# A change to a kernel

A Trainium2 kernel in Tile. Each change is traced through the code before it is run; then its result is given, and at the end why.

## The inputs

The reference program's inputs, by name, type and shape:

~~~text
x: float32 [8, 128, 512]
ctx_4096: float32 [8, 128, 512]
mask_BxSxS2_bk0: bool [8, 128, 128]
L0_xattn_position_bias: float32 [32, 128, 128]
L0_xattn_ln_weight: float32 [512]
L0_xattn_w_q: float32 [4096, 512]
L0_xattn_w_k: float32 [4096, 512]
L0_xattn_w_v: float32 [4096, 512]
L0_xattn_w_out: float32 [512, 4096]
L0_ffn_Wg: float32 [1376, 512]
L0_ffn_Wu: float32 [1376, 512]
L0_ffn_Wd: float32 [512, 1376]
L0_ffn_ag: float32 [1376]
L0_ffn_au: float32 [1376]
L0_ffn_ad: float32 [512]
~~~

## The kernel

This version passes the check below.

~~~python
import itertools
from contextlib import ExitStack
import concourse.bass as bass
import concourse.tile as tile
from concourse import mybir
from concourse.masks import make_identity
from concourse._compat import with_exitstack
F32 = mybir.dt.float32
U8 = mybir.dt.uint8
AF = mybir.ActivationFunctionType
ALU = mybir.AluOpType
AX = mybir.AxisListType
PSUM = bass.MemoryType.PSUM
P = 128
BS = 32
EPS = 1e-5
MASKED = 3.0e38
FLOOR = -1.0e38
TINY = 1.0e-30
@with_exitstack
def xattn_ffn_kernel(
    ctx: ExitStack,
    tc: tile.TileContext,
    x: bass.AP,
    ctxT: bass.AP,
    mask: bass.AP,
    pbias: bass.AP,
    lnw: bass.AP,
    wqT: bass.AP,
    wkT: bass.AP,
    wvT: bass.AP,
    woT: bass.AP,
    wgT: bass.AP,
    wuT: bass.AP,
    wdT: bass.AP,
    ag: bass.AP,
    au: bass.AP,
    ad: bass.AP,
    out: bass.AP,
):
    nc = tc.nc
    B, S, D = x.shape
    H = pbias.shape[0]
    INTER = wgT.shape[1]
    T = B * S
    DC = D // P
    GH = 4
    NG = H // GH
    GW = GH * P
    TH = T // 512
    NI = (INTER + P - 1) // P
    assert S == P and D == 512 and T == 1024
    HC = DC // 2
    HW = GW // 2
    ADD, SUB = ALU.add, ALU.subtract
    def pools(stack):
        def pool(name, bufs=1, **kw):
            return stack.enter_context(tc.tile_pool(name=name, bufs=bufs, **kw))
        return pool
    pool = pools(ctx)
    const = pool("const")
    dram = pool("dram", space=bass.MemoryType.DRAM)
    acts = pool("acts", 18, reuse_waits="tile")
    work = pool("work", 2, side="right", reuse_waits="tile")
    small = pool("small", 4, side="right", reuse_waits="tile")
    proj, rows, attn = ExitStack(), ExitStack(), ExitStack()
    toks = pools(proj)("toks", reuse_waits="tile")
    spool = pools(proj)("spool", 2, reuse_waits="tile")
    wpool = pools(proj)("wpool", 3, reuse_waits="tile")
    hpool = pools(rows)("hpool", side="right", reuse_waits="tile")
    ps_mm, ps_tp, ps = (pools(attn)(f"ps{n}", 2, space=PSUM) for n in ("mm", "tp", "at"))
    def load_w(name, src):
        t = wpool.tile([P, DC, GW], F32, tag="w", name=name)
        nc.sync.dma_start(t, src.rearrange("(c p) n -> p c n", p=P))
        return t
    def load_kv(g):
        cols = bass.ts(g, GW)
        return load_w(f"wk{g}", wkT[:, cols]), load_w(f"wv{g}", wvT[:, cols])
    def load_q(g):
        return load_w(f"wq{g}", wqT[:, bass.ts(g, GW)])
    ctx_sb = toks.tile([P, DC + 3, T], F32, tag="ctx", name="ctx_sb")
    wk0 = wpool.tile([P, DC, GW], F32, tag="w", name="wk0")
    wv0 = wpool.tile([P, DC, GW], F32, tag="w", name="wv0")
    def load_part(eng, t, src, fh, cols):
        eng.dma_start(
            t[:, bass.ts(fh, HC), cols],
            src[bass.ts(fh, D // 2), cols].rearrange("(c p) n -> p c n", p=P),
        )
    lo, hi = slice(0, HW), slice(HW, GW)
    for c in (2, 3):
        nc.scalar.dma_start(wk0[:, c, lo], wkT[bass.ts(c, P), lo])
        nc.sync.dma_start(ctx_sb[:, c, :512], ctxT[bass.ts(c, P), :512])
    load_part(nc.scalar, wk0, wkT, 0, lo)
    load_part(nc.sync, ctx_sb, ctxT, 0, slice(0, 512))
    for fh in (1, 0):
        load_part(nc.scalar, wv0, wvT, fh, lo)
        load_part(nc.sync, ctx_sb, ctxT, fh, slice(512, T))
        load_part(nc.scalar, wk0, wkT, fh, hi)
    for fh in (1, 0):
        load_part(nc.scalar, wv0, wvT, fh, hi)
    kv_w = {0: (wk0, wv0)}
    x_in = [acts.tile([P, 2, D], F32, tag="a", name=f"x_{i}") for i in range(B // 2)]
    for b in range(B):
        nc.sync.dma_start(x_in[b // 2][:, b % 2, :], x[b])
    q_w = {0: load_q(0)}
    lnw_sb = const.tile([P, DC], F32, name="lnw_sb")
    nc.gpsimd.dma_start(lnw_sb, lnw.rearrange("(c p) -> p c", p=P))
    mask_u8 = work.tile([P, B, S], U8, tag="tt", name="mask_u8")
    nc.gpsimd.dma_start(mask_u8, mask.rearrange("b q k -> q b k"))
    ident = const.tile([P, P], F32, name="ident")
    make_identity(nc, ident)
    mneg = const.tile([P, B, S], F32, name="mneg")
    nc.vector.tensor_scalar(mneg, mask_u8, 1.0, MASKED, ALU.subtract, ALU.mult)
    ag_sb = const.tile([P, NI], F32, name="ag_sb")
    au_sb = const.tile([P, NI], F32, name="au_sb")
    ad_sb = const.tile([P, D], F32, name="ad_sb")
    def rstd_of(dst, src, scale):
        nc.vector.tensor_scalar(dst, src, scale, EPS, ALU.mult, ALU.add)
        nc.scalar.activation(dst, dst, AF.Sqrt)
        nc.vector.reciprocal(dst, dst)
    def moments(mv, b, st, src):
        nc.vector.bn_stats(st, src)
        nc.vector.bn_aggr(mv[:, b, :], st)
    def transposed(y, tp):
        for c in range(DC):
            nc.tensor.transpose(tp[:, c, :], y[:, bass.ts(c, P)], ident)
        return tp
    hT = hpool.tile([P, DC + 3, T], F32, tag="hT", name="hT")
    mv1 = const.tile([P, B, 2], F32, name="mv1")
    rs1 = const.tile([P, B], F32, name="rs1")
    def norm1(b):
        st = small.tile([P, nc.vector.BN_STATS_DIM], F32, tag="st", name=f"st_{b}")
        xb = x_in[b // 2][:, b % 2, :]
        moments(mv1, b, st, xb)
        rs = rs1[:, b : b + 1]
        rstd_of(rs, mv1[:, b, 1:2], 1.0)
        y = work.tile([P, D], F32, tag="s", name=f"y_{b}", bufs=3)
        nc.vector.tensor_scalar(
            y, xb, mv1[:, b, 0:1], rs, ALU.subtract, ALU.mult
        )
        sq = work.tile([P, D], F32, tag="aT", name=f"sq_{b}")
        ss = small.tile([P, 1], F32, tag="ss", name=f"ss_{b}")
        nc.scalar.activation(sq, y, AF.Square, accum_out=ss)
        rr = small.tile([P, 1], F32, tag="rr", name=f"rr_{b}")
        rstd_of(rr, ss, 1.0 / D)
        hn = work.tile([P, D], F32, tag="pT", name=f"hn_{b}", bufs=4)
        nc.scalar.activation(hn, y, AF.Copy, scale=rr)
        return b, hn
    def norm1_T(b, hn):
        tp = transposed(hn, ps_tp.tile([P, DC, P], F32, tag="pt", name="tp"))
        nc.vector.tensor_tensor(
            hT[:, :DC, bass.ts(b, S)], tp, lnw_sb.unsqueeze(2).to_broadcast([P, DC, P]), ALU.mult
        )
    def sums_a(eng, a11, a12, a21, a22, s1, s2, s4):
        eng.tensor_tensor(s1, a21, a22, ADD)
        eng.tensor_tensor(s2, s1, a11, SUB)
        eng.tensor_tensor(a21, a11, a21, SUB)
        eng.tensor_tensor(s4, a12, s2, SUB)
        return {1: a11, 2: a12, 3: s4, 4: a22, 5: s1, 6: s2, 7: a21}
    def sums_b(eng, b11, b12, b21, b22, t1, t2, t4, eng3=None):
        eng.tensor_tensor(t1, b12, b11, SUB)
        eng.tensor_tensor(t2, b22, t1, SUB)
        (eng3 or eng).tensor_tensor(b12, b22, b12, SUB)
        eng.tensor_tensor(t4, b21, t2, SUB)
        return {1: b11, 2: b21, 3: b22, 4: t4, 5: t1, 6: t2, 7: b12}
    def combine_rows(name, w):
        a11, a12 = w[:, :HC, :HW], w[:, HC:, :HW]
        a21, a22 = w[:, :HC, HW:], w[:, HC:, HW:]
        s = spool.tile([P, 3, HC, HW], F32, tag="S", name=f"S_{name}")
        s1, s2, s4 = s[:, 0], s[:, 1], s[:, 2]
        return sums_a(nc.gpsimd, a11, a12, a21, a22, s1, s2, s4)
    def combine_tokens(src):
        b11, b12 = src[:, :HC, :512], src[:, :HC, 512:]
        b21, b22 = src[:, HC:DC, :512], src[:, HC:DC, 512:]
        t1, t2, t4 = (
            src[:, DC + i, :].rearrange("p (c n) -> p c n", c=HC) for i in range(3)
        )
        return sums_b(nc.vector, b11, b12, b21, b22, t1, t2, t4, nc.gpsimd)
    def seven(name, tiles, product, part, pool, tag="mm"):
        def bank(i):
            return [
                pool.tile([P, 512], F32, tag=tag, name=f"mm_{name}_{i}_{t}") for t in tiles
            ]
        m = bank(2)
        for t in tiles:
            product(2, t, m[t], True)
            nc.scalar.copy(part(1, 1, t), m[t])
            yield
        m = bank(1)
        for t in tiles:
            product(1, t, m[t], True)
            nc.vector.tensor_tensor(part(1, 1, t), part(1, 1, t), m[t], ADD)
            yield
        for i, r, c in ((6, 1, 2), (7, 2, 2), (4, 2, 1)):
            for t in tiles:
                product(i, t, m[t], False)
                nc.scalar.copy(part(r, c, t), m[t])
                yield
        m = bank(5)
        for i, r, c in ((5, 2, 2), (3, 1, 2)):
            for t in tiles:
                product(i, t, m[t], i == 5)
                nc.vector.tensor_tensor(part(r, c, t), part(r, c, t), m[t], ADD)
                yield
    def project_T(name, w, src, heads):
        for j in range(GH):
            heads.append(acts.tile([P, T], F32, tag="a", name=f"{name}_{j}"))
        def product(i, t, out, first):
            for c in range(HC):
                nc.tensor.matmul(
                    out, w[i][:, c, bass.ts(t, P)], src[i][:, c, :],
                    start=(first and c == 0), stop=(c == HC - 1), skip_group_check=True,
                )
        def part(r, c, t):
            return heads[2 * (r - 1) + t][:, bass.ts(c - 1, 512)]
        yield from seven(name, range(2), product, part, ps_mm)
    def project_V(name, w, src, pairs, *banks):
        for i in range(B // 2):
            pairs.append(acts.tile([P, 2, GW], F32, tag="a", name=f"{name}_{i}"))
        def product(i, t, out, first):
            for k in range(2):
                for c in range(HC):
                    nc.tensor.matmul(
                        out[:, bass.ts(k, HW)],
                        src[i][:, c, bass.ts(2 * t + k, S)], w[i][:, c, :],
                        start=(first and k == 0 and c == 0), stop=(c == HC - 1),
                        skip_group_check=True,
                    )
        def part(r, c, t):
            return pairs[2 * (c - 1) + t][:, :, bass.ts(r - 1, HW)]
        yield from seven(name, range(2), product, part, *banks)
    def probabilities(g, b, qT, kT, pb):
        cols = bass.ts(b, S)
        n = f"{g}_{b}"
        s = work.tile([P, GH, S], F32, tag="s", name=f"s_{n}", bufs=3)
        nc.gpsimd.tensor_tensor(
            s, pb, mneg[:, b : b + 1, :].to_broadcast([P, GH, S]), ALU.add
        )
        sc = ps.tile([P, GH, S], F32, tag="sc", name=f"sc_{n}")
        for j in range(GH):
            nc.tensor.matmul(
                sc[:, j, :], qT[:, j, bass.ts(b % 2, S)], kT[j][:, cols], start=True, stop=True
            )
        nc.vector.tensor_tensor(s, sc, s, ALU.add)
        mx = small.tile([P, GH], F32, tag="mx", name=f"mx_{n}")
        nc.vector.tensor_reduce(mx, s, AX.X, ALU.max)
        nmx = small.tile([P, GH], F32, tag="nmx", name=f"nmx_{n}")
        nc.vector.tensor_scalar(nmx, mx, FLOOR, -1.0, ALU.max, ALU.mult)
        sm = small.tile([P, GH], F32, tag="sm", name=f"sm_{n}")
        for j in range(GH):
            nc.scalar.activation(
                s[:, j, :], s[:, j, :], AF.Exp,
                bias=nmx[:, j : j + 1], accum_out=sm[:, j : j + 1],
            )
        ri = small.tile([P, GH], F32, tag="ri", name=f"ri_{n}")
        nc.vector.tensor_scalar_max(ri, sm, TINY)
        nc.vector.reciprocal(ri, ri)
        nc.vector.tensor_tensor(
            s, s, ri.unsqueeze(2).to_broadcast([P, GH, S]), ALU.mult
        )
        return s
    turned = [
        dram.tile([4, BS, 4, GH * BS], F32, tag=f"turned{n}", name=f"turned_{n}")
        for n in range(4)
    ]
    turns = itertools.cycle(turned)
    def transpose_p(g, b, p):
        n = f"{g}_{b}"
        tt = work.tile([P, 4, GH, BS], F32, tag="tt", name=f"tt_{n}")
        nc.vector.transpose(tt, p.rearrange("q h (j r) -> q j h r", r=BS))
        d = next(turns)
        nc.sync.dma_start(
            d.rearrange("i c j n -> (i c) (j n)"), tt.rearrange("p j h c -> p (j h c)")
        )
        pT = work.tile([P, 4, GH, BS], F32, tag="pT", name=f"pT_{n}", bufs=4)
        for j in range(4):
            nc.sync.dma_start(
                pT[bass.ts(j, BS)].rearrange("r i h c -> r i (h c)"),
                d[:, :, j, :].rearrange("i r n -> r i n"),
            )
        return pT
    att = [
        [dram.tile([P, 2, GH, S], F32, name=f"att_{g}_{i}") for i in range(B // 2)]
        for g in range(NG)
    ]
    def attend(g, b, pT, v):
        n = f"{g}_{b}"
        av = ps.tile([P, GH, S], F32, tag="av", name=f"av_{n}")
        for j in range(GH):
            nc.tensor.matmul(
                av[:, j, :], v[b // 2][:, b % 2, bass.ts(j, P)], pT[:, :, j, :],
                start=True, stop=True,
            )
        aT = work.tile([P, GH, S], F32, tag="aT", name=f"aT_{n}")
        nc.scalar.copy(aT, av)
        nc.sync.dma_start(att[g][b // 2][:, b % 2], aT)
    pend = []
    def advance(lag):
        while len(pend) > lag:
            attend(*pend.pop(0))
    def kv(g, out):
        wk, wv = kv_w.pop(g)
        kT, v = [], []
        out[g] = kT, v
        keys = project_T(f"k{g}", combine_rows(f"k{g}", wk), ctx_t, kT)
        if g:
            yield from keys
            yield from project_V(f"v{g}", combine_rows(f"v{g}", wv), ctx_t, v, ps_mm)
        else:
            yield from itertools.islice(keys, 4)
            values = project_V(f"v{g}", combine_rows(f"v{g}", wv), ctx_t, v, ps, "sc")
            yield from itertools.islice(values, 4)
            yield from keys
            yield from values
    queries = [dram.tile([P, GH, T], F32, name=f"queries_{g}") for g in range(NG)]
    ctx_t = combine_tokens(ctx_sb)
    kvs = {}
    normed = []
    for n, _ in enumerate(kv(0, kvs)):
        if n % 2 == 1 and 5 <= n < 5 + 2 * B:
            normed.append(norm1((n - 5) // 2))
        if n % 2 == 1 and 11 <= n < 11 + 2 * B:
            norm1_T(*normed.pop(0))
    for n in normed:
        norm1_T(*n)
    h_t = combine_tokens(hT)
    res_scale = const.tile([P, B], F32, name="res_scale")
    res_bias = const.tile([P, B], F32, name="res_bias")
    nc.vector.tensor_scalar_add(res_scale, rs1, 1.0)
    nc.vector.tensor_tensor(res_bias, mv1[:, :, 0], rs1, ALU.mult)
    nc.vector.tensor_scalar_mul(res_bias, res_bias, -1.0)
    nf = INTER // P
    for t, src in ((ag_sb, ag), (au_sb, au)):
        nc.sync.dma_start(t[:, :nf], src[: nf * P].rearrange("(c p) -> p c", p=P))
        if INTER % P:
            nc.sync.dma_start(t[: INTER % P, nf : nf + 1], src[nf * P :].unsqueeze(1))
    nc.sync.dma_start(ad_sb, ad.partition_broadcast(P))
    for g in range(NG):
        if g + 1 < NG:
            q_w[g + 1] = load_q(g + 1)
        else:
            kv_w[1] = load_kv(1)
        heads = []
        for _ in project_T(f"q{g}", combine_rows(f"q{g}", q_w.pop(g)), h_t, heads):
            pass
        for j in range(GH):
            nc.sync.dma_start(queries[g][:, j, :], heads[j])
    rows.close()
    outp = ExitStack()
    wos = pools(outp)("wosA", 2, side="right", reuse_waits="tile")
    wo_t = {}
    def load_wo(g):
        src = woT[bass.ts(g, GW), :].rearrange("(c p) n -> p c n", p=P)
        if g == NG - 1:
            up, dn, t12, t4 = (
                acts.tile([P, 2, D], F32, tag="a", name=f"wo{g}_{k}") for k in range(4)
            )
            nc.sync.dma_start(up, src[:, :HC])
            nc.sync.dma_start(dn, src[:, HC:])
            t1, t2, t4 = (
                t.rearrange("p (c n) -> p c n", c=HC) for t in (t12[:, 0], t12[:, 1], t4[:, 0])
            )
        else:
            w = wos.tile([P, GH, D], F32, tag="w", name=f"wo{g}")
            nc.sync.dma_start(w, src)
            t = wos.tile([P, 3, HC, HW], F32, tag="T", name=f"T_o{g}")
            up, dn, t1, t2, t4 = w[:, :HC], w[:, HC:], t[:, 0], t[:, 1], t[:, 2]
        wo_t[g] = sums_b(
            nc.gpsimd, up[:, :, :HW], up[:, :, HW:], dn[:, :, :HW], dn[:, :, HW:], t1, t2, t4
        )
    def attended(g, i):
        a = acts.tile([P, 2, GH, S], F32, tag="a", name=f"a_{g}_{i}")
        nc.sync.dma_start(a, att[g][i])
        s = acts.tile([P, 3, HC, S], F32, tag="a", name=f"S_a{g}_{i}")
        return sums_a(
            nc.vector, a[:, 0, :HC], a[:, 0, HC:], a[:, 1, :HC], a[:, 1, HC:],
            s[:, 0], s[:, 1], s[:, 2],
        )
    def by_product(banks):
        return {n: banks[k // 2][:, k % 2, :] for k, n in enumerate((1, 2, 6, 7, 4, 5, 3))}
    def out_products(i, order, banks):
        m = by_product(banks)
        for g in order:
            sa = attended(g, i)
            for k, n in enumerate((1, 2, 6, 7, 4, 5, 3)):
                for c in range(HC):
                    nc.tensor.matmul(
                        m[n], sa[n][:, c, :], wo_t[g][n][:, c, :],
                        start=(g == order[0] and c == 0 and k % 2 == 0),
                        stop=(g == order[-1] and c == HC - 1), skip_group_check=True,
                    )
            yield
    def load_bias(g):
        pb = work.tile([P, GH, S], F32, tag="pb", name=f"pb{g}")
        nc.sync.dma_start(pb, pbias[g * GH : (g + 1) * GH].rearrange("h q k -> q h k"))
        return pb
    def load_queries(g, i):
        q = acts.tile([P, GH, 2 * S], F32, tag="a", name=f"q_{g}_{i}")
        nc.sync.dma_start(q, queries[g][:, :, bass.ts(i, 2 * S)])
        return q
    todo = [(g, i) for g in range(NG) for i in range(B // 2)]
    biases, ahead = {0: load_bias(0)}, {}
    for n in todo[:2]:
        ahead[n] = load_queries(*n)
    for g in range(NG):
        kT, v = kvs.pop(g)
        pb = biases.pop(g)
        if g + 1 < NG:
            biases[g + 1] = load_bias(g + 1)
        if g + 2 < NG:
            kv_w[g + 2] = load_kv(g + 2)
        products = kv(g + 1, kvs) if g + 1 < NG else iter(())
        if g in (1, 2):
            load_wo(g - 1)
        if g == NG - 1:
            proj.close()
            wos = pools(outp)("wosB", NG - 3, reuse_waits="tile")
            first_banks = [
                pl.tile([P, 2, HW], F32, tag=tag, name=f"m{k}_0")
                for k, (pl, tag) in enumerate(((ps_mm, "mm"), (ps_mm, "mm"), (ps_tp, "pt"), (ps_tp, "pt")))
            ]
            first_out = out_products(0, list(range(NG)), first_banks)
        for b in range(B):
            if b % 2 == 0:
                qT = ahead.pop((g, b // 2))
                at = todo.index((g, b // 2)) + 2
                if at < len(todo):
                    ahead[todo[at]] = load_queries(*todo[at])
            p = probabilities(g, b, qT, kT, pb)
            pend.append((g, b, transpose_p(g, b, p), v))
            advance(3)
            for _ in range(4 if b % 2 else 3):
                next(products, None)
            if g == NG - 1:
                if b < NG - 3:
                    load_wo(b + 2)
                if b < NG - 1:
                    next(first_out)
    load_wo(NG - 1)
    advance(0)
    next(first_out)
    attn.close()
    ps = pool("psO", 7, space=PSUM, reuse_waits="tile")
    mv2 = const.tile([P, B, 2], F32, name="mv2")
    rs2 = const.tile([P, B], F32, name="rs2")
    def residual(i, xs, m, banks):
        r1, r2 = xs[:, 0, :], xs[:, 1, :]
        u = work.tile([P, 2, HW], F32, tag="s", name=f"u_{i}", bufs=3)
        w = work.tile([P, HW], F32, tag="s", name=f"u7_{i}", bufs=3)
        nc.scalar.copy(u[:, 0], m[1])
        nc.vector.tensor_tensor(u[:, 1], u[:, 0], m[6], ADD)
        nc.vector.tensor_tensor(w, u[:, 1], m[7], ADD)
        nc.vector.tensor_tensor(r1[:, :HW], r1[:, :HW], m[2], ADD)
        nc.gpsimd.tensor_tensor(r1[:, :HW], r1[:, :HW], u[:, 0], ADD)
        nc.vector.tensor_tensor(r1[:, HW:], r1[:, HW:], m[5], ADD)
        nc.vector.tensor_tensor(r1[:, HW:], r1[:, HW:], m[3], ADD)
        nc.gpsimd.tensor_tensor(r1[:, HW:], r1[:, HW:], u[:, 1], ADD)
        nc.vector.tensor_tensor(r2, r2, banks[2][:].rearrange("p a n -> p (a n)"), ADD)
        nc.vector.tensor_tensor(
            r2.rearrange("p (a n) -> p a n", a=2), r2.rearrange("p (a n) -> p a n", a=2),
            w.unsqueeze(1).to_broadcast([P, 2, HW]), ADD,
        )
    h2 = {}
    def norm2(i, xs):
        for k in range(2):
            st = small.tile([P, nc.vector.BN_STATS_DIM], F32, tag="st", name=f"st2_{i}_{k}")
            moments(mv2, 2 * i + k, st, xs[:, k, :])
        pair = slice(2 * i, 2 * i + 2)
        rstd_of(rs2[:, pair], mv2[:, pair, 1], 1.0)
        ys = []
        for b in (2 * i, 2 * i + 1):
            y = work.tile([P, D], F32, tag="aT", name=f"y2_{b}")
            nc.vector.tensor_scalar(
                y, xs[:, b % 2, :], mv2[:, b, 0:1], rs2[:, b : b + 1], ALU.subtract, ALU.mult
            )
            ys.append((b, y))
        return ys
    def norm2_T(b, y):
        th, cols = b * S // 512, bass.ds(b * S % 512, S)
        if (0, th) not in h2:
            for f in range(2):
                h2[f, th] = acts.tile([P, HC, 512], F32, tag="a", name=f"h2_{f}_{th}")
        tp = transposed(y, ps.tile([P, DC, P], F32, tag="tp", name="tp2", bufs=1))
        nc.vector.tensor_copy(h2[0, th][:, :, cols], tp[:, :HC])
        nc.scalar.copy(h2[1, th][:, :, cols], tp[:, HC:])
    x1, ys, banks = [], [], first_banks
    for i in range(B // 2):
        last = i + 1 == B // 2
        order = [2, 3, 4, 5, 6, 7, 0, 1] if last else list(range(NG))
        if i:
            banks = [ps.tile([P, 2, HW], F32, tag="m", name=f"m{k}_{i}") for k in range(4)]
            for n, _ in enumerate(out_products(i, order, banks)):
                if n == 2:
                    for y in ys:
                        norm2_T(*y)
        m = by_product(banks)
        x1.append(acts.tile([P, 2, D], F32, tag="a", name=f"x1_{i}"))
        for k in range(2):
            b = 2 * i + k
            nc.sync.dma_start(x1[i][:, k, :], x[b])
            nc.scalar.activation(
                x1[i][:, k, :], x1[i][:, k, :], AF.Identity,
                bias=res_bias[:, b : b + 1], scale=res_scale[:, b : b + 1],
            )
        if last:
            outp.close()
        else:
            residual(i, x1[i], m, banks)
            ys = norm2(i, x1[i])
    fw = pool("fw", 4, reuse_waits="tile")
    wdp = pool("wdp", reuse_waits="tile")
    actp = pool("act", NI, reuse_waits="tile")
    NP = NI // 2
    def load_gate_up(i, eng=nc.sync):
        c0, n = i * 2 * P, min(2 * P, INTER - i * 2 * P)
        tiles = []
        for nm, src in (("wg", wgT), ("wu", wuT)):
            t = fw.tile([P, DC, 2 * P], F32, tag="w", name=f"{nm}_{i}")
            eng.dma_start(
                t[:, :, :n], src[:, c0 : c0 + n].rearrange("(c p) n -> p c n", p=P)
            )
            tiles.append(t)
        return tiles
    def load_down():
        t = wdp.tile([P, NI, D], F32, tag="wd", name="wd")
        full = INTER // P
        nc.sync.dma_start(t[:, :full, :], wdT[: full * P, :].rearrange("(c p) n -> p c n", p=P))
        if INTER % P:
            nc.sync.dma_start(t[: INTER % P, full, :], wdT[full * P :, :])
        return t
    act = [actp.tile([P, T], F32, tag="act", name=f"act_{ic}") for ic in range(NI)]
    alone = load_gate_up(NP, nc.gpsimd)
    gate_up = [load_gate_up(0, nc.gpsimd)]
    residual(i, x1[i], m, banks)
    ys = norm2(i, x1[i])
    def gated(act, gate, up, ic, m, sg):
        nc.scalar.activation(sg, gate, AF.Sigmoid, scale=ag_sb[:m, ic : ic + 1])
        nc.vector.scalar_tensor_tensor(
            sg, gate, ag_sb[:m, ic : ic + 1], sg, ALU.mult, ALU.mult
        )
        nc.vector.scalar_tensor_tensor(
            act, up, au_sb[:m, ic : ic + 1], sg, ALU.mult, ALU.mult
        )
    def last_slice(th):
        ic, m = NI - 1, INTER - (NI - 1) * P
        o = []
        for w, nm in zip(alone, ("gp", "up")):
            o.append(ps.tile([P, 512], F32, tag="m", name=f"{nm}_{th}"))
            for c in range(DC):
                nc.tensor.matmul(
                    o[-1][:m], w[:, c, :m], h2[c // HC, th][:, c % HC, :],
                    start=(c == 0), stop=(c == DC - 1),
                )
        sg = work.tile([P, 512], F32, tag="pT", name=f"sg_{th}", bufs=4)
        gated(act[ic][:m, bass.ts(th, 512)], o[0][:m], o[1][:m], ic, m, sg[:m])
    last_slice(0)
    for y in ys:
        norm2_T(*y)
    t1, t2, t3, t4 = (
        acts.tile([P, HC, 512], F32, tag="a", name=f"T{n}_h2") for n in range(1, 5)
    )
    nc.vector.tensor_tensor(t1, h2[0, 1], h2[0, 0], SUB)
    nc.gpsimd.tensor_tensor(t3, h2[1, 1], h2[0, 1], SUB)
    nc.vector.tensor_tensor(t2, h2[1, 1], t1, SUB)
    nc.vector.tensor_tensor(t4, h2[1, 0], t2, SUB)
    h2_t = {1: h2[0, 0], 2: h2[1, 0], 3: h2[1, 1], 4: t4, 5: t1, 6: t2, 7: t3}
    for i in range(NP):
        ws, gate = [], [acts.tile([P, T], F32, tag="a", name=f"gate_{i}_{r}") for r in range(2)]
        for nm, w in zip("gu", gate_up[i]):
            s = fw.tile([P, 3, HC, P], F32, tag="S", name=f"S_{nm}{i}")
            ws.append(sums_a(
                nc.gpsimd, w[:, :HC, :P], w[:, HC:, :P], w[:, :HC, P:], w[:, HC:, P:],
                s[:, 0], s[:, 1], s[:, 2],
            ))
        if i + 1 < NP:
            gate_up.append(load_gate_up(i + 1))
        if i == 0:
            wd = load_down()
        def product(n, t, out, first):
            for c in range(HC):
                nc.tensor.matmul(
                    out, ws[t][n][:, c, :], h2_t[n][:, c, :],
                    start=(first and c == 0), stop=(c == HC - 1), skip_group_check=True,
                )
        def part(r, c, t):
            return (gate[r - 1], act[2 * i + r - 1])[t][:, bass.ts(c - 1, 512)]
        for n, _ in enumerate(seven(f"f{i}", range(2), product, part, ps, "m")):
            if i == 0 and n == 3:
                last_slice(1)
        for r in range(2):
            ic = 2 * i + r
            sg = acts.tile([P, T], F32, tag="a", name=f"sg_{ic}")
            gated(act[ic], gate[r], act[ic], ic, P, sg)
    for b in range(B):
        r = work.tile([P, D], F32, tag="aT", name=f"r_{b}")
        parts = 1 if b + 1 < B else 2
        for k in range(parts):
            cols = bass.ts(k, D // parts)
            o = ps.tile([P, D // parts], F32, tag="m", name=f"dn_{b}_{k}")
            for n, ic in enumerate([NI - 1, *range(NI - 1)]):
                m = min(P, INTER - ic * P)
                nc.tensor.matmul(
                    o, act[ic][:m, bass.ts(b, S)], wd[:m, ic, cols],
                    start=(n == 0), stop=(n == NI - 1),
                )
            nc.vector.tensor_tensor(r[:, cols], o, ad_sb[:, cols], ALU.mult)
            nc.vector.tensor_tensor(r[:, cols], r[:, cols], x1[b // 2][:, b % 2, cols], ALU.add)
            nc.sync.dma_start(out[b][:, cols], r[:, cols])
_OUT = ((8, 128, 512), 'float32')
def kernel(**inputs):
    import numpy as _np
    import concourse.bacc as _bacc
    import concourse.tile as _tile
    from concourse import mybir as _mybir
    from concourse.bass_utils import run_bass_kernel_spmd as _run
    a = {k: _np.asarray(v) for k, v in inputs.items()}
    c = a["ctx_4096"]
    laid = {
        "x": a["x"],
        "ctxT": c.reshape(-1, c.shape[-1]).T,
        "mask": a["mask_BxSxS2_bk0"],
        "pbias": a["L0_xattn_position_bias"],
        "lnw": a["L0_xattn_ln_weight"],
        "wqT": a["L0_xattn_w_q"].T,
        "wkT": a["L0_xattn_w_k"].T,
        "wvT": a["L0_xattn_w_v"].T,
        "woT": a["L0_xattn_w_out"].T,
        "wgT": a["L0_ffn_Wg"].T,
        "wuT": a["L0_ffn_Wu"].T,
        "wdT": a["L0_ffn_Wd"].T,
        "ag": a["L0_ffn_ag"],
        "au": a["L0_ffn_au"],
        "ad": a["L0_ffn_ad"],
    }
    nc = _bacc.Bacc("TRN2", target_bir_lowering=False, num_devices=1)
    arrays, args = {}, []
    for name, v in laid.items():
        v = _np.ascontiguousarray(v)
        arrays[f"in_{name}_dram"] = v
        args.append(nc.dram_tensor(f"in_{name}_dram", v.shape, _mybir.dt.from_np(v.dtype), kind="ExternalInput").ap())
    args.append(nc.dram_tensor("out_0_dram", _OUT[0], _mybir.dt.from_np(_np.dtype(_OUT[1])), kind="ExternalOutput").ap())
    with _tile.TileContext(nc) as tc:
        xattn_ffn_kernel(tc, *args)
    r = _run(nc, [arrays], core_ids=[0])
    return r.results[0]["out_0_dram"]
~~~

## The check

Each version is built for the chip and then run in the instruction-level simulator with its race detector on. The run must end, and the outputs must be finite and agree with the reference within bounds. A version can fail by a data race, a semaphore race, a deadlock, NaN or inf, wrong values, a read of memory that it has not written, or a refusal by the build. The simulator fills memory that was never written with NaN and refuses most reads of bytes that still belong to an earlier tile. Tile gives a tile its slot at its first write; tiles of one tag take their slots in the order in which the code first writes them, while other ready work may be reordered; a deadlock over slots is found when the kernel is built. The race detector takes semaphore waits and drains, with what follows from them, as order. Queue order serves between TensorE's matmuls and transposes, except in the row-tile case below; on another engine it does not order a compute instruction's write after an earlier compute instruction's read, whatever the distance. It also counts as data races, when nothing orders them, two engines on one PSUM bank and 32-partition quadrant, reads included; two matmuls from different row tiles of one tiling mode into one bank and quadrant; and two Pool instructions in which different Q7 cores both read or both write the same 16 partitions, the cores being counted from each operand's start partition. A wait on an engine's compute instruction covers its earlier compute instructions. Most reads of SBUF or PSUM bytes last written under another tensor's name are refused, padding included.

## Change 1, to the kernel above

~~~diff
--- before.py
+++ after.py
@@ -61,14 +61,12 @@
     const = pool("const")
     dram = pool("dram", space=bass.MemoryType.DRAM)
     acts = pool("acts", 18, reuse_waits="tile")
-    work = pool("work", 2, side="right", reuse_waits="tile")
     small = pool("small", 4, side="right", reuse_waits="tile")
-    proj, rows, attn = ExitStack(), ExitStack(), ExitStack()
+    proj, first, attn = ExitStack(), ExitStack(), ExitStack()
     toks = pools(proj)("toks", reuse_waits="tile")
-    spool = pools(proj)("spool", 2, reuse_waits="tile")
-    wpool = pools(proj)("wpool", 3, reuse_waits="tile")
-    hpool = pools(rows)("hpool", side="right", reuse_waits="tile")
-    ps_mm, ps_tp, ps = (pools(attn)(f"ps{n}", 2, space=PSUM) for n in ("mm", "tp", "at"))
+    qw = [pools(first)(f"qw{n}", reuse_waits="tile") for n in range(2)]
+    hpool = pools(first)("hpool", side="right", reuse_waits="tile")
+    psq = pools(first)("psq", 2, space=PSUM)
     def load_w(name, src):
         t = wpool.tile([P, DC, GW], F32, tag="w", name=name)
         nc.sync.dma_start(t, src.rearrange("(c p) n -> p c n", p=P))
@@ -77,10 +75,12 @@
         cols = bass.ts(g, GW)
         return load_w(f"wk{g}", wkT[:, cols]), load_w(f"wv{g}", wvT[:, cols])
     def load_q(g):
-        return load_w(f"wq{g}", wqT[:, bass.ts(g, GW)])
+        w = qw[g % 2].tile([P, DC, GW], F32, tag="w", name=f"wq{g}")
+        nc.sync.dma_start(w, wqT[:, bass.ts(g, GW)].rearrange("(c p) n -> p c n", p=P))
+        return w
     ctx_sb = toks.tile([P, DC + 3, T], F32, tag="ctx", name="ctx_sb")
-    wk0 = wpool.tile([P, DC, GW], F32, tag="w", name="wk0")
-    wv0 = wpool.tile([P, DC, GW], F32, tag="w", name="wv0")
+    wk0 = qw[0].tile([P, DC, GW], F32, tag="w", name="wk0")
+    wv0 = qw[1].tile([P, DC, GW], F32, tag="w", name="wv0")
     def load_part(eng, t, src, fh, cols):
         eng.dma_start(
             t[:, bass.ts(fh, HC), cols],
@@ -102,10 +102,9 @@
     x_in = [acts.tile([P, 2, D], F32, tag="a", name=f"x_{i}") for i in range(B // 2)]
     for b in range(B):
         nc.sync.dma_start(x_in[b // 2][:, b % 2, :], x[b])
-    q_w = {0: load_q(0)}
     lnw_sb = const.tile([P, DC], F32, name="lnw_sb")
     nc.gpsimd.dma_start(lnw_sb, lnw.rearrange("(c p) -> p c", p=P))
-    mask_u8 = work.tile([P, B, S], U8, tag="tt", name="mask_u8")
+    mask_u8 = acts.tile([P, B, S], U8, tag="a", name="mask_u8")
     nc.gpsimd.dma_start(mask_u8, mask.rearrange("b q k -> q b k"))
     ident = const.tile([P, P], F32, name="ident")
     make_identity(nc, ident)
@@ -125,7 +124,7 @@
         for c in range(DC):
             nc.tensor.transpose(tp[:, c, :], y[:, bass.ts(c, P)], ident)
         return tp
-    hT = hpool.tile([P, DC + 3, T], F32, tag="hT", name="hT")
+    hT = hpool.tile([P, 7, 7, 256], F32, tag="hT", name="hT")
     mv1 = const.tile([P, B, 2], F32, name="mv1")
     rs1 = const.tile([P, B], F32, name="rs1")
     def norm1(b):
@@ -134,23 +133,25 @@
         moments(mv1, b, st, xb)
         rs = rs1[:, b : b + 1]
         rstd_of(rs, mv1[:, b, 1:2], 1.0)
-        y = work.tile([P, D], F32, tag="s", name=f"y_{b}", bufs=3)
+        yt = acts.tile([P, 2, D], F32, tag="a", name=f"y_{b}")
+        y, hn = yt[:, 0], yt[:, 1]
         nc.vector.tensor_scalar(
             y, xb, mv1[:, b, 0:1], rs, ALU.subtract, ALU.mult
         )
-        sq = work.tile([P, D], F32, tag="aT", name=f"sq_{b}")
         ss = small.tile([P, 1], F32, tag="ss", name=f"ss_{b}")
-        nc.scalar.activation(sq, y, AF.Square, accum_out=ss)
+        nc.scalar.activation(hn, y, AF.Square, accum_out=ss)
         rr = small.tile([P, 1], F32, tag="rr", name=f"rr_{b}")
         rstd_of(rr, ss, 1.0 / D)
-        hn = work.tile([P, D], F32, tag="pT", name=f"hn_{b}", bufs=4)
         nc.scalar.activation(hn, y, AF.Copy, scale=rr)
         return b, hn
     def norm1_T(b, hn):
-        tp = transposed(hn, ps_tp.tile([P, DC, P], F32, tag="pt", name="tp"))
-        nc.vector.tensor_tensor(
-            hT[:, :DC, bass.ts(b, S)], tp, lnw_sb.unsqueeze(2).to_broadcast([P, DC, P]), ALU.mult
-        )
+        tp = transposed(hn, psq.tile([P, DC, P], F32, tag="C", name="tp"))
+        th, tq, cols = b // 4, b // 2 % 2, bass.ts(b % 2, S)
+        for f in range(2):
+            nc.vector.tensor_tensor(
+                hT[:, 2 * f + th, tq : tq + 3 : 2, cols], tp[:, bass.ts(f, HC)],
+                lnw_sb[:, bass.ts(f, HC)].unsqueeze(2).to_broadcast([P, HC, P]), ALU.mult,
+            )
     def sums_a(eng, a11, a12, a21, a22, s1, s2, s4):
         eng.tensor_tensor(s1, a21, a22, ADD)
         eng.tensor_tensor(s2, s1, a11, SUB)
@@ -163,12 +164,12 @@
         (eng3 or eng).tensor_tensor(b12, b22, b12, SUB)
         eng.tensor_tensor(t4, b21, t2, SUB)
         return {1: b11, 2: b21, 3: b22, 4: t4, 5: t1, 6: t2, 7: b12}
-    def combine_rows(name, w):
+    def combine_rows(name, w, spool):
         a11, a12 = w[:, :HC, :HW], w[:, HC:, :HW]
         a21, a22 = w[:, :HC, HW:], w[:, HC:, HW:]
         s = spool.tile([P, 3, HC, HW], F32, tag="S", name=f"S_{name}")
         s1, s2, s4 = s[:, 0], s[:, 1], s[:, 2]
-        return sums_a(nc.gpsimd, a11, a12, a21, a22, s1, s2, s4)
+        return {"all": s, **sums_a(nc.gpsimd, a11, a12, a21, a22, s1, s2, s4)}
     def combine_tokens(src):
         b11, b12 = src[:, :HC, :512], src[:, :HC, 512:]
         b21, b22 = src[:, HC:DC, :512], src[:, HC:DC, 512:]
@@ -202,7 +203,7 @@
                 product(i, t, m[t], i == 5)
                 nc.vector.tensor_tensor(part(r, c, t), part(r, c, t), m[t], ADD)
                 yield
-    def project_T(name, w, src, heads):
+    def project_T(name, w, src, heads, *banks):
         for j in range(GH):
             heads.append(acts.tile([P, T], F32, tag="a", name=f"{name}_{j}"))
         def product(i, t, out, first):
@@ -213,7 +214,7 @@
                 )
         def part(r, c, t):
             return heads[2 * (r - 1) + t][:, bass.ts(c - 1, 512)]
-        yield from seven(name, range(2), product, part, ps_mm)
+        yield from seven(name, range(2), product, part, *banks)
     def project_V(name, w, src, pairs, *banks):
         for i in range(B // 2):
             pairs.append(acts.tile([P, 2, GW], F32, tag="a", name=f"{name}_{i}"))
@@ -229,6 +230,94 @@
         def part(r, c, t):
             return pairs[2 * (c - 1) + t][:, :, bass.ts(r - 1, HW)]
         yield from seven(name, range(2), product, part, *banks)
+    BLOCK = {1: 0, 7: 1, 2: 2, 3: 3, 5: 4, 6: 5, 4: 6}
+    def inner_tokens(eng, v):
+        eng.tensor_tensor(v[:, :, 4], v[:, :, 1], v[:, :, 0], SUB)
+        eng.tensor_tensor(v[:, :, 5], v[:, :, 3], v[:, :, 4], SUB)
+        eng.tensor_tensor(v[:, :, 1], v[:, :, 3], v[:, :, 1], SUB)
+        eng.tensor_tensor(v[:, :, 6], v[:, :, 2], v[:, :, 5], SUB)
+    def combine_tokens2():
+        def quad(n):
+            return hT[:, n, :4]
+        nc.vector.tensor_tensor(quad(4), quad(1), quad(0), SUB)
+        nc.vector.tensor_tensor(quad(5), quad(3), quad(4), SUB)
+        nc.gpsimd.tensor_tensor(quad(1), quad(3), quad(1), SUB)
+        nc.vector.tensor_tensor(quad(6), quad(2), quad(5), SUB)
+        inner_tokens(nc.vector, hT[:, 4:7])
+        inner_tokens(nc.vector, hT[:, 1:4:2])
+    def combine_rows2(name, w, pool):
+        outer = combine_rows(name, w, pool)
+        raw = w.rearrange("p (m k) (n r c) -> p m n k r c", m=2, n=2, k=2, r=2)
+        i4 = pool.tile([P, 3, 2, 2, P], F32, tag="i4", name=f"i4_{name}")
+        i3 = pool.tile([P, 3, 3, P], F32, tag="i3", name=f"i3_{name}")
+        three = outer["all"]
+        def inner(at, s1, s2, s4):
+            return sums_a(nc.gpsimd, at(0, 0), at(1, 0), at(0, 1), at(1, 1), s1, s2, s4)
+        four = inner(lambda k, r: raw[:, :, :, k, r], *(i4[:, n] for n in range(3)))
+        rest = inner(lambda k, r: three[:, :, k, bass.ts(r, P)], *(i3[:, n] for n in range(3)))
+        def operand(i, k):
+            if i in (3, 5, 6):
+                return rest[k][:, {5: 0, 6: 1, 3: 2}[i]]
+            m, n = {1: (0, 0), 2: (1, 0), 7: (0, 1), 4: (1, 1)}[i]
+            return four[k][:, m, n]
+        return operand
+    STREAMS = {"A": (2, 1), "B": (6, 7), "C": (4, 5), "D": (3,)}
+    INNER = ((2, 1, 1), (1, 1, 1), (6, 1, 2), (7, 2, 2), (4, 2, 1), (5, 2, 2), (3, 1, 2))
+    def project_T2(name, w, dst, before):
+        kept, banks = {}, {}
+        for n, (k, r, c) in enumerate(INNER):
+            for tag, pair in STREAMS.items():
+                if k in (2, 1, 5):
+                    banks[tag] = psq.tile(
+                        [P, len(pair), 256], F32, tag=tag, name=f"mm_{name}_{tag}{k}"
+                    )
+                m = banks[tag]
+                for h, i in enumerate(pair):
+                    nc.tensor.matmul(
+                        m[:, h], w(i, k), hT[:, BLOCK[i], BLOCK[k]],
+                        start=(k in (2, 1, 5) and h == 0), stop=True, skip_group_check=True,
+                    )
+                if (tag, r) not in kept:
+                    kept[tag, r] = acts.tile(
+                        [P, 2, len(pair), 256], F32, tag="a", name=f"{name}_{tag}{r}"
+                    )
+                to = kept[tag, r][:, c - 1]
+                if k in (1, 5, 3):
+                    nc.vector.tensor_tensor(to, to, m, ADD)
+                else:
+                    nc.scalar.copy(to, m)
+            if k not in (1, 5, 3):
+                for _ in range(4):
+                    if before:
+                        before.pop(0)()
+        todo = []
+        def add(eng, a, b):
+            todo.append(lambda: eng.tensor_tensor(a, a, b, ADD))
+        def store(a, row, col, r):
+            todo.append(lambda: nc.sync.dma_start(
+                dst[:, 2 * row + r - 1, bass.ts(col, 512)].rearrange("p (q n) -> p q n", q=2), a
+            ))
+        parts = {}
+        for r in (1, 2):
+            for tag, pair in STREAMS.items():
+                for h, i in enumerate(pair):
+                    parts[i, r] = kept[tag, r][:, :, h]
+        for r in (1, 2):
+            m = {i: parts[i, r] for i in range(1, 8)}
+            add(nc.vector, m[2], m[1])
+            store(m[2], 0, 0, r)
+            add(nc.vector, m[6], m[1])
+        for r in (1, 2):
+            m = {i: parts[i, r] for i in range(1, 8)}
+            add(nc.vector, m[7], m[6])
+            add(nc.vector, m[6], m[5])
+            add(nc.gpsimd, m[5], m[7])
+            store(m[5], 1, 1, r)
+            add(nc.vector, m[4], m[7])
+            store(m[4], 1, 0, r)
+            add(nc.vector, m[6], m[3])
+            store(m[6], 0, 1, r)
+        return todo
     def probabilities(g, b, qT, kT, pb):
         cols = bass.ts(b, S)
         n = f"{g}_{b}"
@@ -302,13 +391,16 @@
         wk, wv = kv_w.pop(g)
         kT, v = [], []
         out[g] = kT, v
-        keys = project_T(f"k{g}", combine_rows(f"k{g}", wk), ctx_t, kT)
         if g:
-            yield from keys
-            yield from project_V(f"v{g}", combine_rows(f"v{g}", wv), ctx_t, v, ps_mm)
+            sk = combine_rows(f"k{g}", wk, spool)
+            yield from project_T(f"k{g}", sk, ctx_t, kT, ps_mm)
+            sv = combine_rows(f"v{g}", wv, spool)
+            yield from project_V(f"v{g}", sv, ctx_t, v, ps_mm)
         else:
+            keys = project_T(f"k{g}", combine_rows(f"k{g}", wk, qw[0]), ctx_t, kT, psq, "A")
             yield from itertools.islice(keys, 4)
-            values = project_V(f"v{g}", combine_rows(f"v{g}", wv), ctx_t, v, ps, "sc")
+            sv = combine_rows(f"v{g}", wv, qw[1])
+            values = project_V(f"v{g}", sv, ctx_t, v, psq, "B")
             yield from itertools.islice(values, 4)
             yield from keys
             yield from values
@@ -321,9 +413,14 @@
             normed.append(norm1((n - 5) // 2))
         if n % 2 == 1 and 11 <= n < 11 + 2 * B:
             norm1_T(*normed.pop(0))
+        if n == 11 + B:
+            inner_tokens(nc.vector, hT[:, 0:3:2])
     for n in normed:
         norm1_T(*n)
-    h_t = combine_tokens(hT)
+    combine_tokens2()
+    keys0 = dram.tile([P, GH, T], F32, name="keys0")
+    for j in range(GH):
+        nc.sync.dma_start(keys0[:, j], kvs[0][0][j])
     res_scale = const.tile([P, B], F32, name="res_scale")
     res_bias = const.tile([P, B], F32, name="res_bias")
     nc.vector.tensor_scalar_add(res_scale, rs1, 1.0)
@@ -335,17 +432,25 @@
         if INTER % P:
             nc.sync.dma_start(t[: INTER % P, nf : nf + 1], src[nf * P :].unsqueeze(1))
     nc.sync.dma_start(ad_sb, ad.partition_broadcast(P))
+    left, rows = [], combine_rows2("q0", load_q(0), qw[0])
     for g in range(NG):
+        now = rows
         if g + 1 < NG:
-            q_w[g + 1] = load_q(g + 1)
-        else:
-            kv_w[1] = load_kv(1)
-        heads = []
-        for _ in project_T(f"q{g}", combine_rows(f"q{g}", q_w.pop(g)), h_t, heads):
-            pass
-        for j in range(GH):
-            nc.sync.dma_start(queries[g][:, j, :], heads[j])
-    rows.close()
+            rows = combine_rows2(f"q{g + 1}", load_q(g + 1), qw[(g + 1) % 2])
+        left = project_T2(f"q{g}", now, queries[g], left)
+    for do in left:
+        do()
+    first.close()
+    spool = pools(proj)("spool", 2, reuse_waits="tile")
+    wpool = pools(proj)("wpool", 3, reuse_waits="tile")
+    work = pool("work", 2, side="right", reuse_waits="tile")
+    ps_mm, ps_tp, ps = (
+        pools(attn)(f"ps{n}", 2, space=PSUM, reuse_waits="tile") for n in ("mm", "tp", "at")
+    )
+    kv_w[1] = load_kv(1)
+    for j in range(GH):
+        kvs[0][0][j] = acts.tile([P, T], F32, tag="a", name=f"k0_{j}")
+        nc.sync.dma_start(kvs[0][0][j], keys0[:, j])
     outp = ExitStack()
     wos = pools(outp)("wosA", 2, side="right", reuse_waits="tile")
     wo_t = {}
~~~

### Trace

**Step 1. The hunks, in order.**
- Pools: `work`, `spool`, `wpool` and the `ps_*` pools move later. `first` holds `qw0`, `qw1`, right-side `hpool`, and `psq` (2 bufs, tags A to D).
- `load_q`, `wk0` and `wv0` use `qw[0]` and `qw[1]`, tag `w`. The early query load goes, and `mask_u8` moves to `acts`.
- `hT` becomes `[P, 7, 7, 256]`.
- `norm1` keeps `y` and `hn` in one `acts` tile. `norm1_T` writes two feature halves and takes bank tag C.
- `combine_rows` takes a pool and returns `"all"`. `project_T` takes its banks.
- New: `inner_tokens`, `combine_tokens2`, `combine_rows2`, `project_T2`.
- `kv(0)` uses `psq` A and B, and an early `inner_tokens` runs at `n == 11 + B`.
- Keys of group 0 go to DRAM `keys0` and return later.
- The query loop carries a work list `left`; the attention pools open after it.

**Step 2. Space in the first phase.**
Does it fit? `NI` hangs on INTER; 11 is assumed, and any NI from 9 to 16 pads to the same 64 bytes.
- const: 32+512+4096+64+64+2048+64+32+32+32+64+32 = 7072 bytes.
- acts: 18×4096 = 73728. toks: 28672.
- Each `qw`: 8192 (w) + 6144 (S) + 6144 (i4) + 4608 (i3) = 25088, so 50176 for two.
- `hT`: 7·7·256·4 = 50176. small: 7 tags of 4×32, so 896.

The sum is 210720. The Trainium skill's SBUF page leaves about 208 KiB, so about 2,100 bytes remain. PSUM holds four tags of two one-bank tiles, exactly eight banks. Both fit by these numbers.

**Step 3. Stack order of the pools.**
On the left, `first` sits above `toks`. It closes before `spool` and `wpool` open there. On the right, `hpool` sits above `small`, then `work` and `wosA` follow. Every close takes the top, so `proj.close()` finds `wpool`, `spool`, `toks` uncovered.

**Step 4. `acts` slots in the first phase.**
Can 18 slots lock up? x 4, k 4, v 4 and about four y tiles give 16, and the mask is freed by `mneg`. In q0, v 4 + k 4 (until stored) + 8 kept makes 16. In q1, v 4 + eight of q0 + four r=1 tiles makes 16. Four more are wanted at k=7. By then eight list items have run (four after k=2, four after k=6), and item 5 is the last use of stream A's `m[1]` for r=2. Both A tiles are free, which gives exactly 18. No cycle appears.

**Step 5. Weight operands.**
`raw` splits `w` into m (feature half), k (chunk), n (row half), r (row block). `four` takes (m,n) = (0,0), (1,0), (0,1), (1,1) for operands 1, 2, 7, 4. The outer in-place `a21` has already run, so (0,1) is operand 7. `three` is s1, s2, s4, for operands 5, 6, 3, computed before the inner writes change `raw`. `operand` matches all of it. Refilling `qw[0]` for q2 is emitted after `project_T2` of q0, so its readers come first.

**Step 6. PSUM accumulation in `project_T2`.**
For k in (2, 1, 5), `start` is set at h=0 only. That clears the whole bank's bits, so h=1 overwrites its own columns. k=6, 7, 4 add onto k=1's bank and k=3 onto k=5's, the same sums as `seven`. All operands are full 128-row tiles at partition 0, so queue order covers the matmuls.

**Step 7. Token blocks.**
`norm1_T` writes outer block 2f+th and inner slots tq and tq+2, so inner slot 1 is chunk 0, second 256 tokens. Calls b=0..3 end at n=17 and fill outer blocks 0 and 2. At n=19, `inner_tokens(nc.vector, hT[:, 0:3:2])` runs `eng.tensor_tensor(v[:, :, 1], v[:, :, 3], v[:, :, 1], SUB)`. It replaces slot 1 of blocks 0 and 2 in place.

Does anything later need that slot raw? `combine_tokens2` does: `quad(4), quad(1), quad(0), SUB` over `:4`. Block 1 is raw there, while slot 1 of block 0 already holds v3−v1. `quad(6)` takes slot 1 of block 2 the same way. Blocks 4 to 6 then go through `inner_tokens` as though raw. Finite but wrong queries follow: a value fault.

**Step 8. The carried list.**
How long is `todo`? The first r loop appends add, store, add: 3×2 = 6. The second appends add, add, add, store, add, store, add, store: 8×2 = 16. The total is 22.

How many are run? `if k not in (1, 5, 3)` stands outside the tag loop and holds for k = 2, 6, 7, 4. Each pops four, so 16. `left = project_T2(..., left)` then binds the new list, and nothing holds the old one. Items 16 to 21 are lost. They belong to r=2: `m[5]+=m[7]`, `store(m[5], 1, 1, 2)`, `m[4]+=m[7]`, `store(m[4], 1, 0, 2)`, `m[6]+=m[3]`, `store(m[6], 0, 1, 2)`.

Only the last group's list is drained, by `for do in left`. The `order` list of 0 to 7 shows NG = 8, so groups 0 to 6 lose these stores.

**Step 9. Who reads those bytes.**
The row index is `2 * row + r - 1`. The missing regions are `queries[g][:, 3, 0:512]`, `[:, 3, 512:1024]` and `[:, 1, 512:1024]`. `queries_g` is a fresh DRAM tile with no other writer. The first `load_queries(0, 0)` reads `queries[0][:, :, 0:256]`, head 3 included. Those bytes were never written and hold NaN. `probabilities` would carry them into `sc` for j=3. The order is fixed in the code, so every schedule meets it.

**Step 10. Remaining places.**
`keys0` is written for all four heads before the reload, under one name. The reloaded `k0_j` are whole tiles. `sq` now shares `hn`, which is written by ScalarE and rewritten by ScalarE; Tile tracks both writes. All of `hT`'s 49 blocks have writers: slots 0 to 3 of blocks 0 to 3 in `norm1_T`, slots 4 to 6 for blocks 0 and 2 early, the rest in `combine_tokens2`. The DMA of `kept[tag, r][:, :, h]` has shape `[P, 2, 256]` on both sides.

**Step 11. Weighing.**
No race, cycle or refusal turned up; the space margin is thin but positive. Two certain faults remain: mixed token blocks (finite, visible only in a comparison) and six dropped list items per group. The second is met first, at the query load of group 0, as a read of DRAM that nothing wrote. The nearest alternative is the same fault reported as NaN further on. The forecast is failure by an unwritten read.

Verdict before the run: it reads memory that it has not written, or goes out of bounds (chance of passing: 3 in 100).

### Result

The version produced NaN or inf.

~~~text
NonfiniteError: queries_0_163 has 32768 nan elements, 25%
~~~

## Trying a fix

Steps 8 and 9 found this: `queries_0_163` is `queries_0`, and 32768 is 128·256, head 3 of the first query load, 25% of its 131072 elements. The leftover list must run before `todo` replaces it. Step 7's early slot 1 replacement is mended too.

~~~diff
--- before.py
+++ after.py
@@ -235,5 +235,4 @@
         eng.tensor_tensor(v[:, :, 4], v[:, :, 1], v[:, :, 0], SUB)
         eng.tensor_tensor(v[:, :, 5], v[:, :, 3], v[:, :, 4], SUB)
-        eng.tensor_tensor(v[:, :, 1], v[:, :, 3], v[:, :, 1], SUB)
         eng.tensor_tensor(v[:, :, 6], v[:, :, 2], v[:, :, 5], SUB)
     def combine_tokens2():
@@ -246,4 +245,5 @@
         inner_tokens(nc.vector, hT[:, 4:7])
         inner_tokens(nc.vector, hT[:, 1:4:2])
+        nc.vector.tensor_tensor(hT[:, :, 1], hT[:, :, 3], hT[:, :, 1], SUB)
     def combine_rows2(name, w, pool):
         outer = combine_rows(name, w, pool)
@@ -291,4 +291,6 @@
                     if before:
                         before.pop(0)()
+        for do in before:
+            do()
         todo = []
         def add(eng, a, b):
~~~

All 22 items now run per group, so every region of `queries` is stored. Slot 1 stays raw until all outer sums and slots 4 to 6 are done. The six late items hold six tiles longer: with 4 of v and 8 new ones the count is 18, and those items need no new tile, so no cycle. A race or the bounds on values could still show a fault that the NaN hid. Chance of passing: 85 in 100.

The patched version passed the check.

The pass confirms that the two repairs together suffice; no run tries either hunk alone, and nothing was run on a chip. The patch cures the lost stores. It emits the last six items, which change 1 never ran, after the next group's products, and it moves the early slot 1 work after the quads. The query loop could instead drain the old list after the call. The forecast's "six late items hold six tiles longer" is false: they touch three tiles, B, C and D of r=2.

## Why change 1 failed

Deferred work must run before its only reference is replaced; the rule comes from how `left` is rebound. Before the change no query store was deferred: `nc.sync.dma_start(queries[g][:, j, :], heads[j])` stored every head within its own group's turn.

A chip would be harmed too (not run): by the code it would never store those queries, and attention would use whatever the DRAM held.

The trace in hindsight. Steps 8 and 9 decided the case, and they hold. Step 11 placed the event as a refused unwritten read and NaN only as the alternative; the check reported NaN.

Step 7's second fault is real in the code, but the NaN came first, so no run shows it alone. The patched version lacks it, because slot 1 is replaced after all the quads.

Step 2 assumed `NI` = 11; the printed list of inputs gives INTER as 1376, which makes it so. The patched version built and passed, which settles its doubts and step 4's about space and slots.

To carry over. When deferred work is drained by a later loop that then rebinds the list, count the items appended against the turns times the pops in each turn, and name the stores left over. When part of an in-place combination is moved earlier, list every later reader of the overwritten slot.
